# A change to a kernel

A Trainium2 kernel in Tile for eight cores. Each change is traced through the code before it is run; then its result is given, and at the end why.

## The inputs

From the reference program:

~~~python
kernel_name = 'mk_sandwich_d2_jaxref_r4_eda5b8'
~~~

The reference program's inputs, by name, type and shape, before any split over the cores:

~~~text
L0_attn_x: bfloat16 [8, 512, 256]
L0_attn_Wq: bfloat16 [256, 1024]
L0_attn_Wk: bfloat16 [256, 1024]
L0_attn_Wv: bfloat16 [256, 1024]
L0_attn_Wo: bfloat16 [1024, 256]
L0_attn_bo: bfloat16 [256]
L0_ffn_weight: bfloat16 [256, 256]
L0_ffn_disha: bfloat16 [64, 256]
L1_attn_Wq: bfloat16 [256, 256]
L1_attn_bq: bfloat16 [256]
L1_attn_Wk: bfloat16 [2, 256, 256]
L1_attn_bk: bfloat16 [2, 256]
L1_attn_Wv: bfloat16 [2, 256, 256]
L1_attn_bv: bfloat16 [2, 256]
L1_attn_Wo: bfloat16 [256, 256]
L1_attn_bo: bfloat16 [256]
L1_attn_ln_g: bfloat16 [256]
L1_attn_ln_b: bfloat16 [256]
L1_ffn_wg: bfloat16 [64, 256]
L1_ffn_shared_w1: bfloat16 [1536, 256]
L1_ffn_shared_w2: bfloat16 [256, 768]
L1_ffn_expert_w1: bfloat16 [64, 1536, 256]
L1_ffn_expert_w2: bfloat16 [64, 256, 768]
~~~

## The kernel

This version passes the check below.

~~~python
import contextlib
import concourse.bass as bass
import concourse.tile as tile
from concourse import mybir
from concourse.kernels.custom_comms.mesh import tile_mesh_allgather_device, tile_mesh_alltoall_device
AL = mybir.AluOpType
AF = mybir.ActivationFunctionType
BF = mybir.dt.bfloat16
F32 = mybir.dt.float32
I32 = mybir.dt.int32
U32 = mybir.dt.uint32
GROUPS = [list(range(8))]
C8 = ("core_a", "core_b", "hbm")
JOFF = [0, 512, 1024, 896]
def input_shard_spec():
    return {
        "L0_attn_x": (C8, None, None),
        "L1_ffn_expert_w1": (C8, None, None),
        "L1_ffn_expert_w2": (C8, None, None),
    }
def kernel(tc, ins, outs):
    nc = tc.nc
    out = outs[0]
    PE, DVE, ACT, POOL, SP = nc.tensor, nc.vector, nc.scalar, nc.gpsimd, nc.sync
    xall = nc.dram_tensor("xall_d", [4096, 256], BF)
    wexp = nc.dram_tensor("wexp_d", [8, 4096], BF)
    part = nc.dram_tensor("part_d", [4096 + 160, 256], BF)
    with contextlib.ExitStack() as st:
        P = st.enter_context(tc.tile_pool(name="persist", bufs=1))
        W = st.enter_context(tc.tile_pool(name="work", bufs=2))
        xb = P.tile([128, 4, 256], BF, name="xb")
        SP.dma_start(out=xb[:], in_=ins["L0_attn_x"][:, :, :].rearrange("b (j p) c -> p (b j) c", p=128))
        apool_cm = tc.tile_pool(name="attnp", bufs=1)
        A = apool_cm.__enter__()
        wq = A.tile([128, 2, 1024], BF, name="wq")
        wk = A.tile([128, 2, 1024], BF, name="wk")
        wv = A.tile([128, 2, 1024], BF, name="wv")
        wo = A.tile([128, 8, 256], BF, name="wo")
        SP.dma_start(out=wq[:], in_=ins["L0_attn_Wq"][:, :].rearrange("(k p) f -> p k f", p=128))
        SP.dma_start(out=wk[:], in_=ins["L0_attn_Wk"][:, :].rearrange("(k p) f -> p k f", p=128))
        SP.dma_start(out=wv[:], in_=ins["L0_attn_Wv"][:, :].rearrange("(k p) f -> p k f", p=128))
        SP.dma_start(out=wo[:], in_=ins["L0_attn_Wo"][:, :].rearrange("(k p) f -> p k f", p=128))
        ACT.preload_act_table_set("natural_log_exp_and_others")
        eps = P.tile([128, 1], F32, name="eps")
        DVE.memset(eps[:], 1e-5)
        ident = P.tile([128, 128], BF, name="ident")
        DVE.memset(ident[:], 0.0)
        POOL.affine_select(out=ident[:], in_=ident[:], compare_op=AL.not_equal, fill=1.0, base=0, pattern=[[-1, 128]], channel_multiplier=1)
        jf = P.tile([128, 4], F32, name="jf")
        POOL.iota(jf[:], pattern=[[128, 4]], base=0, channel_multiplier=1, allow_small_or_imprecise_dtypes=True)
        fexp = P.tile([128, 4, 16], F32, name="fexp")
        for h in range(16):
            ACT.activation(out=fexp[:, :, h], in_=jf[:], func=AF.Exp, scale=-(2.0 ** (-(h + 1) / 2.0)))
        ones = P.tile([1, 512], BF, name="ones")
        DVE.memset(ones[:], 1.0)
        onec = P.tile([128, 1], BF, name="onec")
        DVE.memset(onec[:], 1.0)
        n512 = P.tile([1, 1], BF, name="n512")
        DVE.memset(n512[:], 512.0)
        rows = P.tile([1, 256 * 6], BF, name="rows")
        rsl = {}
        off = 0
        for nm, n in [("L0_attn_bo", 256), ("L1_attn_bk", 512), ("L1_attn_bv", 512), ("L1_attn_bo", 256)]:
            src = ins[nm]
            src = src[:, :].rearrange("(o a) b -> o (a b)", o=1) if len(src.shape) == 2 else src[:].rearrange("(o a) -> o a", o=1)
            SP.dma_start(out=rows[:, off:off + n], in_=src)
            rsl[nm] = rows[:, off:off + n]
            off += n
        cols = P.tile([128, 3, 2], BF, name="cols")
        with nc.allow_non_contiguous_dma(reason="256 element vectors"):
            for n, nm in enumerate(["L1_attn_ln_b", "L1_attn_ln_g", "L1_attn_bq"]):
                SP.dma_start(out=cols[:, n, :], in_=ins[nm][:].rearrange("(k p) -> p k", p=128), allow_slow_non_contiguous=True)
        dis = P.tile([128, 256], BF, name="dis")
        SP.dma_start(out=dis[0:64, :], in_=ins["L0_ffn_disha"][:, :])
        SP.dma_start(out=dis[64:128, :], in_=ins["L0_ffn_disha"][:, :])
        w1q = P.tile([128, 2, 256], BF, name="w1q")
        SP.dma_start(out=w1q[:], in_=ins["L1_attn_Wq"][:, :].rearrange("(k p) f -> p k f", p=128))
        wkv = P.tile([128, 2, 4, 256], BF, name="wkv")
        for k in range(2):
            SP.dma_start(out=wkv[:, :, k, :], in_=ins["L1_attn_Wk"][k, :, :].rearrange("(k p) f -> p k f", p=128))
            SP.dma_start(out=wkv[:, :, 2 + k, :], in_=ins["L1_attn_Wv"][k, :, :].rearrange("(k p) f -> p k f", p=128))
        w1o = P.tile([128, 2, 256], BF, name="w1o")
        SP.dma_start(out=w1o[:], in_=ins["L1_attn_Wo"][:, :].rearrange("(k p) f -> p k f", p=128))
        fw = P.tile([128, 2, 256], BF, name="fw")
        SP.dma_start_transpose(out=fw[:], in_=ins["L0_ffn_weight"][:, :])
        wgT = P.tile([128, 2, 64], BF, name="wgT")
        SP.dma_start_transpose(out=wgT[:], in_=ins["L1_ffn_wg"][:, :])
        s1T = P.tile([128, 2, 1536], BF, name="s1T")
        SP.dma_start_transpose(out=s1T[:], in_=ins["L1_ffn_shared_w1"][:, :])
        s2T = P.tile([128, 6, 256], BF, name="s2T")
        SP.dma_start_transpose(out=s2T[:], in_=ins["L1_ffn_shared_w2"][:, :])
        e1T = [P.tile([128, 2, 1536], BF, name=f"e1T{e}") for e in range(8)]
        e2T = [P.tile([128, 6, 256], BF, name=f"e2T{e}") for e in range(8)]
        for e in range(8):
            SP.dma_start_transpose(out=e1T[e][:], in_=ins["L1_ffn_expert_w1"][e, :, :])
            SP.dma_start_transpose(out=e2T[e][:], in_=ins["L1_ffn_expert_w2"][e, :, :])
        xr = P.tile([128, 4, 256], F32, name="xr")
        dlt = P.tile([128, 4], F32, name="dlt")
        GRP = ((0, 1), (2, 3))
        def ln_stats(srcs, tagp):
            mv = W.tile([128, 4, 2], F32, name="mv" + tagp, tag="mv", bufs=4)
            lv = W.tile([128, 4], F32, name="lv" + tagp, tag="lv", bufs=4)
            rs = W.tile([128, 4], F32, name="rs" + tagp, tag="rs", bufs=4)
            for g in GRP:
                for i in g:
                    b6 = W.tile([128, 6], F32, name="b6" + tagp, tag="b6", bufs=4)
                    DVE.bn_stats(out=b6[:], in_=srcs[i])
                    DVE.bn_aggr(out=mv[:, i, :], in_=b6[:])
                gs = slice(g[0], g[-1] + 1)
                ACT.activation(out=lv[:, gs], in_=mv[:, gs, 1], func=AF.Ln, bias=eps[:, 0:1])
                ACT.activation(out=rs[:, gs], in_=lv[:, gs], func=AF.Exp, scale=-0.5)
            return mv, rs
        def rsqrt(var, n, tagp):
            w = W.tile([128, 5, 4], F32, name="nr" + tagp, tag="nr", bufs=4)
            v, y, a, b = w[:, 0, 0:n], w[:, 1, 0:n], w[:, 2, 0:n], w[:, 3, 0:n]
            DVE.tensor_scalar(out=v, in0=var, scalar1=1e-5, scalar2=None, op0=AL.add)
            DVE.tensor_scalar(out=a.bitcast(I32), in0=v.bitcast(I32), scalar1=1, scalar2=None, op0=AL.logical_shift_right)
            DVE.tensor_scalar(out=y.bitcast(I32), in0=a.bitcast(I32), scalar1=-1.0, scalar2=float(0x5F3759DF), op0=AL.mult, op1=AL.add)
            for _ in range(3):
                DVE.tensor_tensor(out=a, in0=y, in1=y, op=AL.mult)
                DVE.scalar_tensor_tensor(out=b, in0=a, scalar=-0.5, in1=v, op0=AL.mult, op1=AL.mult)
                DVE.scalar_tensor_tensor(out=y, in0=b, scalar=1.5, in1=y, op0=AL.add, op1=AL.mult)
            return y
        def normalize(dst, srcs, mv, rs):
            for i, s in enumerate(srcs):
                DVE.tensor_scalar(out=dst[i], in0=s, scalar1=mv[:, i, 0:1], scalar2=rs[:, i:i + 1], op0=AL.subtract, op1=AL.mult)
        def residual_ln(ysrcs, tagp, first=False):
            mv, rs = ln_stats(ysrcs, tagp)
            for i, s in enumerate(ysrcs):
                DVE.scalar_tensor_tensor(out=xr[:, i, :], in0=s, scalar=rs[:, i:i + 1], in1=(xb if first else xr)[:, i, :], op0=AL.mult, op1=AL.add)
            if first:
                POOL.tensor_tensor(out=dlt[:], in0=mv[:, :, 0], in1=rs[:], op=AL.mult)
            else:
                dt_ = W.tile([128, 4], F32, name="dt" + tagp, tag="dt")
                POOL.tensor_tensor(out=dt_[:], in0=mv[:, :, 0], in1=rs[:], op=AL.mult)
                POOL.tensor_tensor(out=dlt[:], in0=dlt[:], in1=dt_[:], op=AL.add)
        def ln_x(tagp, src=None):
            srcs = [(src if src is not None else xr)[:, i, :] for i in range(4)]
            mv, rs = ln_stats(srcs, tagp)
            xn = W.tile([128, 4, 256], BF, name="xn" + tagp, tag="xn")
            normalize([xn[:, i, :] for i in range(4)], srcs, mv, rs)
            return xn
        def transp(xn, psp, tagp):
            xT = W.tile([128, 2, 512], BF, name="xT" + tagp, tag="xT")
            for i in range(4):
                pt = psp.tile([128, 2, 128], BF, name="pt" + tagp, tag="g")
                for k in range(2):
                    PE.transpose(pt[:, k, :], xn[:, i, k * 128:(k + 1) * 128], ident[:])
                eng = ACT.copy if i % 2 else DVE.tensor_copy
                eng(out=xT[:, :, i * 128:(i + 1) * 128], in_=pt[:])
            return xT
        bmask = P.tile([128, 128], F32, name="bmask")
        bds = P.tile([128, 128], BF, name="bds")
        iot = P.tile([128, 160], F32, name="iot")
        sval = P.tile([128, 2], F32, name="sval")
        svh = P.tile([128, 2], F32, name="svh")
        pint = P.tile([128, 1], I32, name="pint")
        bint = P.tile([128, 2], I32, name="bint")
        base2 = P.tile([128, 2], BF, name="base2")
        big = P.tile([128, 4], F32, name="big")
        zero = P.tile([128, 1024], BF, name="zero")
        fwe = P.tile([128, 2, 256], BF, name="fwe")
        colf = P.tile([128, 2, 2], F32, name="colf")
        w1og = P.tile([128, 2, 256], BF, name="w1og")
        brow2 = P.tile([1, 256], BF, name="brow2")
        flag = P.tile([1, 1], I32, name="flag")
        slopes = P.tile([128, 16], F32, name="slopes")
        def late_constants(psp):
            for h in range(16):
                POOL.memset(slopes[:, h:h + 1], -(2.0 ** (-(h + 1) / 2.0)))
            POOL.memset(bmask[:], 2.0 ** -20)
            bm3 = bmask[:].rearrange("p (b c) -> p b c", c=16)
            POOL.affine_select(out=bm3, in_=bm3, compare_op=AL.is_ge, fill=0.0, base=0, pattern=[[-16, 8], [0, 16]], channel_multiplier=1)
            POOL.affine_select(out=bm3, in_=bm3, compare_op=AL.is_ge, fill=0.0, base=15, pattern=[[16, 8], [0, 16]], channel_multiplier=-1)
            POOL.memset(bds[:], 1.0)
            POOL.affine_select(out=bds[:], in_=bds[:], compare_op=AL.is_gt, fill=0.0, base=0, pattern=[[1, 128]], channel_multiplier=-1)
            bd3 = bds[:].rearrange("p (b c) -> p b c", c=32)
            POOL.affine_select(out=bd3, in_=bd3, compare_op=AL.is_ge, fill=0.0, base=0, pattern=[[-32, 4], [0, 32]], channel_multiplier=1)
            POOL.iota(iot[:], pattern=[[1, 160]], base=0, channel_multiplier=0, allow_small_or_imprecise_dtypes=True)
            POOL.iota(sval[:], pattern=[[80, 2]], base=0, channel_multiplier=1, allow_small_or_imprecise_dtypes=True)
            POOL.tensor_scalar(out=svh[:], in0=sval[:], scalar1=0.5, scalar2=None, op0=AL.add)
            POOL.iota(pint[:], pattern=[[0, 1]], base=0, channel_multiplier=1)
            DVE.tensor_scalar(out=bint[:, 0:1], in0=pint[:], scalar1=28, scalar2=7, op0=AL.bitwise_and, op1=AL.logical_shift_left)
            DVE.tensor_scalar(out=bint[:, 1:2], in0=pint[:], scalar1=3, scalar2=None, op0=AL.bitwise_and)
            DVE.tensor_copy(out=base2[:], in_=bint[:])
            POOL.memset(big[:], 0.0)
            POOL.affine_select(out=big[:], in_=big[:], compare_op=AL.is_ge, fill=1e6, base=0, pattern=[[-32, 4]], channel_multiplier=1)
            POOL.affine_select(out=big[:], in_=big[:], compare_op=AL.is_ge, fill=1e6, base=31, pattern=[[32, 4]], channel_multiplier=-1)
            POOL.memset(zero[:], 0.0)
            for i in range(8):
                SP.dma_start(out=part[i * 512:(i + 1) * 512, :].rearrange("(p j) c -> p (j c)", p=128), in_=zero[:])
            SP.dma_start(out=part[4096:4256, :], in_=zero[0:40, :].rearrange("p (j c) -> p j c", c=256))
            for k in range(2):
                POOL.tensor_tensor(out=fwe[:, k, :], in0=fw[:, k, :], in1=dis[:], op=AL.add)
            POOL.tensor_copy(out=colf[:], in_=cols[:, 1:3, :])
            for k in range(2):
                POOL.tensor_scalar(out=w1og[:, k, :], in0=w1o[:, k, :], scalar1=colf[:, 0, k:k + 1], scalar2=None, op0=AL.mult)
            pb = psp.tile([1, 256], F32, name="pb", tag="g")
            for k in range(2):
                PE.matmul(pb[:], lhsT=cols[:, 0, k:k + 1], rhs=w1o[:, k, :], start=k == 0, stop=False)
            PE.matmul(pb[:], lhsT=ones[:, 0:1], rhs=rsl["L1_attn_bo"], start=False, stop=True)
            DVE.tensor_copy(out=brow2[:], in_=pb[:])
        with contextlib.ExitStack() as s2:
            psX = s2.enter_context(tc.tile_pool(name="psX", bufs=2, space=bass.MemoryType.PSUM))
            psY = s2.enter_context(tc.tile_pool(name="psY", bufs=1, space=bass.MemoryType.PSUM))
            psG = s2.enter_context(tc.tile_pool(name="psG", bufs=3, space=bass.MemoryType.PSUM))
            xn0 = ln_x("a", src=xb)
            xT0 = transp(xn0, psG, "a")
            vaug = A.tile([128, 4, 16, 66], BF, name="vaug")
            POOL.tensor_copy(out=vaug[:, :, :, 64], in_=fexp[:])
            qT = A.tile([128, 8, 512], BF, name="qT")
            kT = A.tile([128, 8, 512], BF, name="kT")
            oT = A.tile([128, 8, 512], BF, name="oT")
            def vproj(fold, dst):
                for jb in range(4):
                    for hf in range(2):
                        pv = psG.tile([128, 8, 64], F32, name="pvv", tag="g")
                        for k in range(2):
                            PE.matmul(pv[:].rearrange("p a b -> p (a b)"), lhsT=xT0[:, k, jb * 128:(jb + 1) * 128], rhs=wv[:, k, hf * 512:(hf + 1) * 512], start=k == 0, stop=k == 1)
                        d = dst[:, jb, hf * 8:(hf + 1) * 8, 0:64]
                        if fold:
                            DVE.tensor_tensor(out=d, in0=pv[:], in1=fexp[:, jb, hf * 8:(hf + 1) * 8].unsqueeze(2).to_broadcast([128, 8, 64]), op=AL.mult)
                        else:
                            DVE.tensor_copy(out=d, in_=pv[:])
            def proj(m):
                for w_, dst in ((wq, qT), (wk, kT)):
                    pq = psG.tile([128, 512], F32, name="pq", tag="g")
                    for k in range(2):
                        PE.matmul(pq[:], lhsT=w_[:, k, m * 128:(m + 1) * 128], rhs=xT0[:, k, :], start=k == 0, stop=k == 1)
                    DVE.tensor_copy(out=dst[:, m, :], in_=pq[:])
            pts = {}
            def scores(m):
                for hh in range(2):
                    sx = psX.tile([128, 1024], F32, name="sx", tag="x")
                    sy = psY.tile([128, 512], F32, name="sy", tag="y")
                    for jb in (0, 1, 3, 2):
                        n = 512 - 128 * jb
                        dst = sy[:, 0:256] if jb == 2 else sx[:, JOFF[jb]:JOFF[jb] + n]
                        PE.matmul(dst, lhsT=kT[hh * 64:hh * 64 + 64, m, jb * 128:(jb + 1) * 128],
                                  rhs=qT[hh * 64:hh * 64 + 64, m, jb * 128:512], start=True, stop=True)
                    pT = A.tile([128, 1536], BF, name="pT", tag="pT", bufs=6)
                    ACT.activation(out=pT[:, 0:1024], in_=sx[:], func=AF.Exp, scale=0.125)
                    ACT.activation(out=pT[:, 1024:1280], in_=sy[:, 0:256], func=AF.Exp, scale=0.125)
                    v = pT[:].rearrange("p (a b) -> p a b", b=512)[:, :, 0:128]
                    POOL.affine_select(out=v, in_=v, compare_op=AL.is_ge, fill=0.0, base=0, pattern=[[0, 3], [1, 128]], channel_multiplier=-1)
                    v = pT[:, 896:1024]
                    POOL.affine_select(out=v, in_=v, compare_op=AL.is_ge, fill=0.0, base=0, pattern=[[1, 128]], channel_multiplier=-1)
                    pts[2 * m + hh] = pT
            def pvmm(m):
                o = A.tile([128, 4, 2, 64], BF, name="o", tag="o", bufs=3)
                for hh in range(2):
                    h = 2 * m + hh
                    pv = psG.tile([128, 4, 65], F32, name="pv", tag="g")
                    for ib in range(4):
                        for jb in range(ib + 1):
                            o_ = JOFF[jb] + (ib - jb) * 128
                            PE.matmul(pv[:, ib, :], lhsT=pts[h][:, o_:o_ + 128], rhs=vaug[:, jb, h, 0:65], start=jb == 0, stop=jb == ib)
                    rec = W.tile([128, 4], F32, name="rec", tag="rec", bufs=4)
                    DVE.reciprocal(out=rec[:], in_=pv[:, :, 64])
                    DVE.tensor_tensor(out=o[:, :, hh, :], in0=pv[:, :, 0:64], in1=rec[:].unsqueeze(2).to_broadcast([128, 4, 64]), op=AL.mult)
                return o
            def otr(m, o):
                pt = psG.tile([128, 4, 128], BF, name="pto", tag="g")
                for ib in range(4):
                    PE.transpose(pt[:, ib, :], o[:, ib, :, :].rearrange("p a b -> p (a b)"), ident[:])
                DVE.tensor_copy(out=oT[:, m, :], in_=pt[:].rearrange("p a b -> p (a b)"))
            def bound_flag():
                sq = A.tile([64, 2, 2, 512], BF, name="sq")
                ss = A.tile([64, 32], F32, name="ssq")
                for n, w_ in enumerate((wq, wk)):
                    for hf in range(2):
                        pg = psG.tile([64, 8, 64], F32, name="pgr", tag="g")
                        for h in range(8):
                            cs = slice((hf * 8 + h) * 64, (hf * 8 + h + 1) * 64)
                            for k in range(2):
                                PE.matmul(pg[:, h, :], lhsT=w_[:, k, cs], rhs=w_[:, k, cs], start=k == 0, stop=k == 1)
                        ACT.activation(out=sq[:, n, hf, :], in_=pg[:].rearrange("p a b -> p (a b)"), func=AF.Square)
                p1 = psG.tile([64, 32], F32, name="pf1", tag="g")
                for n in range(32):
                    PE.matmul(p1[:, n:n + 1], lhsT=sq[:].rearrange("p a b c -> p (a b c)")[:, n * 64:(n + 1) * 64], rhs=onec[0:64, :], start=True, stop=True)
                ACT.copy(out=ss[:], in_=p1[:])
                onef = A.tile([64, 1], F32, name="onef")
                POOL.memset(onef[:], 1.0)
                pf = psG.tile([1, 32], F32, name="pfl", tag="g")
                PE.matmul(pf[:], lhsT=onef[:], rhs=ss[:], start=True, stop=True)
                fr = A.tile([1, 64], F32, name="fr")
                DVE.tensor_copy(out=fr[:, 0:32], in_=pf[:])
                DVE.tensor_tensor(out=fr[:, 32:48], in0=fr[:, 0:16], in1=fr[:, 16:32], op=AL.mult)
                DVE.tensor_reduce(out=fr[:, 48:49], in_=fr[:, 32:48], axis=mybir.AxisListType.X, op=AL.max)
                DVE.tensor_scalar(out=flag[:], in0=fr[:, 48:49], scalar1=16.0, scalar2=None, op0=AL.is_gt)
            def exact_softmax():
                vproj(False, vaug)
                jrow = A.tile([128, 512], F32, name="jrow")
                POOL.iota(jrow[:], pattern=[[1, 512]], base=0, channel_multiplier=0, allow_small_or_imprecise_dtypes=True)
                qf, kf, of = (t[:].rearrange("p a b -> p (a b)") for t in (qT, kT, oT))
                vf = vaug[:].rearrange("p j h c -> p j (h c)")
                with tc.For_i(0, 8, 1) as m:
                    qk = A.tile([128, 1536], BF, name="qk", tag="pT", bufs=6)
                    DVE.tensor_copy(out=qk[:, 0:512], in_=qf[:, bass.ds(m * 512, 512)])
                    DVE.tensor_copy(out=qk[:, 512:1024], in_=kf[:, bass.ds(m * 512, 512)])
                    vm = A.tile([128, 4, 132], BF, name="vm")
                    DVE.tensor_copy(out=vm[:], in_=vf[:, :, bass.ds(m * 132, 132)])
                    o = A.tile([128, 4, 2, 64], BF, name="o", tag="o", bufs=3)
                    for hh in range(2):
                        hp = slice(hh * 64, hh * 64 + 64)
                        for ib in range(4):
                            n = (ib + 1) * 128
                            s_ = psG.tile([128, 512], F32, name="sl", tag="g")
                            PE.matmul(s_[:, 0:n], lhsT=qk[hp, ib * 128:n], rhs=qk[hp, 512:512 + n], start=True, stop=True)
                            sc = A.tile([128, 512], F32, name="sc", tag="sc", bufs=2)
                            DVE.tensor_scalar(out=sc[:, 0:n], in0=jrow[:, 0:n], scalar1=slopes[:, bass.ds(m * 2 + hh, 1)], scalar2=None, op0=AL.mult)
                            DVE.scalar_tensor_tensor(out=sc[:, 0:n], in0=s_[:, 0:n], scalar=0.125, in1=sc[:, 0:n], op0=AL.mult, op1=AL.add)
                            POOL.affine_select(out=sc[:, n - 128:n], in_=sc[:, n - 128:n], compare_op=AL.is_ge, fill=-1e30, base=0, pattern=[[-1, 128]], channel_multiplier=1)
                            md = A.tile([128, 4], F32, name="md", tag="md", bufs=2)
                            DVE.tensor_reduce(out=md[:, 0:1], in_=sc[:, 0:n], axis=mybir.AxisListType.X, op=AL.max)
                            DVE.tensor_scalar(out=md[:, 1:2], in0=md[:, 0:1], scalar1=-1.0, scalar2=None, op0=AL.mult)
                            pe = A.tile([128, 512], BF, name="pe", tag="pe", bufs=2)
                            ACT.activation(out=pe[:, 0:n], in_=sc[:, 0:n], func=AF.Exp, bias=md[:, 1:2])
                            DVE.tensor_reduce(out=md[:, 2:3], in_=pe[:, 0:n], axis=mybir.AxisListType.X, op=AL.add)
                            DVE.reciprocal(out=md[:, 3:4], in_=md[:, 2:3])
                            tp = psG.tile([128, 4, 128], BF, name="tp", tag="g")
                            for jb in range(ib + 1):
                                PE.transpose(tp[:, jb, :], pe[:, jb * 128:(jb + 1) * 128], ident[:])
                            ts = A.tile([128, 4, 128], BF, name="ts", tag="ts", bufs=2)
                            DVE.tensor_copy(out=ts[:, 0:ib + 1, :], in_=tp[:, 0:ib + 1, :])
                            pv = psG.tile([128, 64], F32, name="pvs", tag="g")
                            for jb in range(ib + 1):
                                PE.matmul(pv[:], lhsT=ts[:, jb, :], rhs=vm[:, jb, hh * 66:hh * 66 + 64], start=jb == 0, stop=jb == ib)
                            DVE.tensor_scalar(out=o[:, ib, hh, :], in0=pv[:], scalar1=md[:, 3:4], scalar2=None, op0=AL.mult)
                    pt = psG.tile([128, 4, 128], BF, name="ptx", tag="g")
                    for ib in range(4):
                        PE.transpose(pt[:, ib, :], o[:, ib, :, :].rearrange("p a b -> p (a b)"), ident[:])
                    DVE.tensor_copy(out=of[:, bass.ds(m * 512, 512)], in_=pt[:].rearrange("p a b -> p (a b)"))
            proj(0)
            scores(0)
            proj(1)
            vproj(True, vaug)
            for m in range(8):
                if m < 7:
                    scores(m + 1)
                if m < 6:
                    proj(m + 2)
                otr(m, pvmm(m))
                if m == 0:
                    bound_flag()
                if m == 5:
                    fl = nc.values_load(flag[:], engines=(mybir.EngineType.Pool, mybir.EngineType.Activation, mybir.EngineType.PE, mybir.EngineType.DVE, mybir.EngineType.SP), min_val=0, max_val=1)
                if m == 2:
                    late_constants(psG)
            with tc.If(fl > 0, preferred_fallthrough_block=False):
                exact_softmax()
        def tokmm(lhs, rhs, nk, psp, brow=None, tagp=""):
            ys = []
            for i in range(4):
                py = psp.tile([128, 256], F32, name="py" + tagp, tag="y", bufs=4)
                for k in range(nk):
                    PE.matmul(py[:], lhsT=lhs(k, i), rhs=rhs(k), start=k == 0, stop=(k == nk - 1 and brow is None))
                if brow is not None:
                    PE.matmul(py[:], lhsT=ones[:, 0:128], rhs=brow, start=False, stop=True)
                ys.append(py[:])
            return ys
        with tc.tile_pool(name="psM", bufs=4, space=bass.MemoryType.PSUM) as psM:
            ys = tokmm(lambda k, i: oT[:, k, i * 128:(i + 1) * 128], lambda k: wo[:, k, :], 8, psM, rsl["L0_attn_bo"], "o")
            residual_ln(ys, "o", first=True)
            apool_cm.__exit__(None, None, None)
            lpool_cm = tc.tile_pool(name="l1p", bufs=1)
            L = lpool_cm.__enter__()
            xn1 = ln_x("f")
            xT1 = transp(xn1, psM, "f")
            ys = tokmm(lambda k, i: xT1[:, k, i * 128:(i + 1) * 128], lambda k: fwe[:, k, :], 2, psM, None, "f")
            residual_ln(ys, "f")
            xn2 = ln_x("l")
            pG = psM.tile([128, 2, 256], F32, name="pG", tag="g")
            psc = psM.tile([128, 2], F32, name="psc", tag="g")
            psr = psM.tile([1, 256], F32, name="psr", tag="g")
            for mc in range(2):
                for i in range(4):
                    PE.matmul(pG[:, mc, :], lhsT=xn2[:, i, mc * 128:(mc + 1) * 128], rhs=xn2[:, i, :], start=i == 0, stop=i == 3)
            for mc in range(2):
                for i in range(4):
                    PE.matmul(psc[:, mc:mc + 1], lhsT=xn2[:, i, mc * 128:(mc + 1) * 128], rhs=onec[:], start=i == 0, stop=i == 3)
            for i in range(4):
                PE.matmul(psr[:], lhsT=onec[:], rhs=xn2[:, i, :], start=i == 0, stop=i == 3)
            G = L.tile([128, 2, 256], BF, name="G")
            DVE.tensor_copy(out=G[:], in_=pG[:])
            scol = L.tile([128, 2], BF, name="scol")
            ACT.copy(out=scol[:], in_=psc[:])
            srow = L.tile([1, 256], BF, name="srow")
            ACT.copy(out=srow[:], in_=psr[:])
            bk, bv = rsl["L1_attn_bk"], rsl["L1_attn_bv"]
            T = L.tile([128, 2, 2, 256], BF, name="T")
            for mc in range(2):
                pT_ = psM.tile([128, 512], F32, name="pT_", tag="g")
                for kc in range(2):
                    PE.matmul(pT_[:], lhsT=G[:, kc, mc * 128:(mc + 1) * 128], rhs=wkv[:, kc, 2:4, :].rearrange("p a b -> p (a b)"), start=kc == 0, stop=False)
                PE.matmul(pT_[:], lhsT=srow[:, mc * 128:(mc + 1) * 128], rhs=bv, start=False, stop=True)
                DVE.tensor_tensor(out=T[:, mc, :, :], in0=pT_[:].rearrange("p (a b) -> p a b", b=256), in1=G[:, mc, :].unsqueeze(1).to_broadcast([128, 2, 256]), op=AL.add)
            pu = psM.tile([1, 512], F32, name="pu", tag="g")
            for kc in range(2):
                PE.matmul(pu[:], lhsT=scol[:, kc:kc + 1], rhs=wkv[:, kc, 2:4, :].rearrange("p a b -> p (a b)"), start=kc == 0, stop=False)
            PE.matmul(pu[:], lhsT=n512[:], rhs=bv, start=False, stop=True)
            u = L.tile([1, 2, 256], BF, name="u")
            DVE.tensor_tensor(out=u[:], in0=pu[:].rearrange("p (a b) -> p a b", b=256), in1=srow[:].unsqueeze(1).to_broadcast([1, 2, 256]), op=AL.add)
            xT2 = transp(xn2, psM, "l")
            q1T = L.tile([128, 2, 512], BF, name="q1T")
            for d in range(2):
                pq = psM.tile([128, 512], F32, name="pq1", tag="g")
                for k in range(2):
                    PE.matmul(pq[:], lhsT=w1q[:, k, d * 128:(d + 1) * 128], rhs=xT2[:, k, :], start=k == 0, stop=k == 1)
                DVE.scalar_tensor_tensor(out=q1T[:, d, :], in0=pq[:], scalar=colf[:, 1, d:d + 1], in1=xT2[:, d, :], op0=AL.add, op1=AL.add)
            stt = L.tile([128, 2, 128], BF, name="stt")
            for d in range(2):
                pss = psM.tile([128, 2, 128], F32, name="pss", tag="g")
                ds = slice(d * 128, (d + 1) * 128)
                for kk in range(2):
                    for kc in range(2):
                        PE.matmul(pss[:, kk, :], lhsT=wkv[:, kc, kk, ds], rhs=T[:, kc, kk, ds], start=kc == 0, stop=False)
                    PE.matmul(pss[:, kk, :], lhsT=ident[:], rhs=T[:, d, kk, ds], start=False, stop=False)
                    PE.matmul(pss[:, kk, :], lhsT=bk[:, kk * 256 + d * 128:kk * 256 + (d + 1) * 128], rhs=u[:, kk, ds], start=False, stop=True)
                s0 = W.tile([128, 128], F32, name="s0", tag="s0")
                DVE.tensor_tensor(out=s0[:], in0=pss[:, 0, :], in1=bmask[:], op=AL.mult)
                DVE.tensor_tensor(out=stt[:, d, :], in0=s0[:], in1=pss[:, 1, :], op=AL.mult)
            los = []
            for i in range(4):
                po = psM.tile([128, 256], F32, name="po", tag="y", bufs=4)
                for d in range(2):
                    PE.matmul(po[:, d * 128:(d + 1) * 128], lhsT=q1T[:, d, i * 128:(i + 1) * 128], rhs=stt[:, d, :], start=True, stop=True)
                los.append(po[:])
            mv, rs = ln_stats(los, "li")
            lon = W.tile([128, 4, 256], BF, name="lon", tag="xn")
            normalize([lon[:, i, :] for i in range(4)], los, mv, rs)
            loT = transp(lon, psM, "lo")
            ys = tokmm(lambda k, i: loT[:, k, i * 128:(i + 1) * 128], lambda k: w1og[:, k, :], 2, psM, brow2[:], "l")
            residual_ln(ys, "l")
            xn3 = ln_x("m")
            tile_mesh_allgather_device(tc, xall[:, :].rearrange("(r p j) c -> (r p) (j c)", p=128, j=4), xn3[:].rearrange("p j c -> p (j c)"),
                                       "R p f -> S (R p) f", replica_groups=GROUPS)
            for i in range(4):
                POOL.tensor_scalar(out=xr[:, i, :], in0=xr[:, i, :], scalar1=dlt[:, i:i + 1], scalar2=None, op0=AL.subtract)
            xT3 = transp(xn3, psM, "m")
            pl = psM.tile([128, 4, 64], F32, name="pl", tag="g")
            for i in range(4):
                for k in range(2):
                    PE.matmul(pl[:, i, :], lhsT=xT3[:, k, i * 128:(i + 1) * 128], rhs=wgT[:, k, :], start=k == 0, stop=k == 1)
            lg = L.tile([128, 4, 64], F32, name="lg")
            DVE.tensor_copy(out=lg[:], in_=pl[:])
            m8 = L.tile([128, 4, 8], F32, name="m8")
            lr = L.tile([128, 4, 64], F32, name="lr")
            for i in range(4):
                DVE.max(out=m8[:, i, :], in_=lg[:, i, :])
                DVE.match_replace(out=lr[:, i, :], in_to_replace=m8[:, i, :], in_values=lg[:, i, :], imm_value=-3.0e38)
            msk = L.tile([128, 4, 64], F32, name="msk")
            DVE.tensor_tensor(out=msk[:], in0=lr[:], in1=lg[:], op=AL.not_equal)
            ex = L.tile([128, 4, 64], F32, name="ex")
            DVE.tensor_tensor(out=ex[:], in0=lg[:], in1=m8[:, :, 0:1].to_broadcast([128, 4, 64]), op=AL.subtract)
            ACT.activation(out=ex[:], in_=ex[:], func=AF.Exp)
            we = L.tile([128, 4, 64], F32, name="we")
            DVE.tensor_tensor(out=we[:], in0=ex[:], in1=msk[:], op=AL.mult)
            sm = P.tile([128, 2, 4], F32, name="sm")
            DVE.tensor_reduce(out=sm[:, 0, :], in_=we[:], axis=mybir.AxisListType.X, op=AL.add)
            DVE.tensor_reduce(out=sm[:, 1, :], in_=ex[:], axis=mybir.AxisListType.X, op=AL.add)
            den = P.tile([128, 4], F32, name="den")
            DVE.scalar_tensor_tensor(out=den[:], in0=sm[:, 1, :], scalar=1.1920929e-07, in1=sm[:, 0, :], op0=AL.mult, op1=AL.max)
            DVE.reciprocal(out=den[:], in_=den[:])
            DVE.tensor_tensor(out=we[:], in0=we[:], in1=den[:].unsqueeze(2).to_broadcast([128, 4, 64]), op=AL.mult)
            wgt = L.tile([128, 4, 64], BF, name="wgt")
            DVE.scalar_tensor_tensor(out=wgt[:], in0=we[:], scalar=1e-30, in1=msk[:], op0=AL.max, op1=AL.mult)
            pw = psM.tile([64, 4, 128], BF, name="pw", tag="g")
            for i in range(4):
                PE.transpose(pw[:, i, :], wgt[:, i, :], ident[:])
            wTs = L.tile([64, 512], BF, name="wTs")
            DVE.tensor_copy(out=wTs[:], in_=pw[:].rearrange("p a b -> p (a b)"))
            tile_mesh_alltoall_device(tc, wexp[:, :].rearrange("e (r t) -> e r t", r=8), wTs[:], "R (S e) t -> S e R t", replica_groups=GROUPS)
        lpool_cm.__exit__(None, None, None)
        with contextlib.ExitStack() as s3:
            M = s3.enter_context(tc.tile_pool(name="moe", bufs=1))
            psT = s3.enter_context(tc.tile_pool(name="psT", bufs=1, space=bass.MemoryType.PSUM))
            psR = s3.enter_context(tc.tile_pool(name="psR", bufs=6, space=bass.MemoryType.PSUM))
            psum_y = [psT.tile([128, 2, 256], F32, name=f"psy{i}") for i in range(2)]
            rt = M.tile([128, 2, 256], BF, name="rt")
            ACT.dma_start(out=rt[:, :, 128:256], in_=wexp[:, :].rearrange("(h e) (t c) -> (e t) h c", h=2, c=128))
            msk2 = M.tile([128, 2, 128], F32, name="msk2")
            DVE.tensor_scalar(out=msk2[:], in0=rt[:, :, 128:256], scalar1=0.0, scalar2=None, op0=AL.is_gt)
            inc = M.tile([128, 2, 128], F32, name="inc")
            for h in range(2):
                DVE.tensor_tensor_scan(out=inc[:, h, :], data0=msk2[:, h, :], data1=zero[:, 0:128], initial=0.0, op0=AL.add, op1=AL.add)
            tot = M.tile([128, 2], BF, name="tot")
            DVE.tensor_copy(out=tot[:], in_=inc[:, :, 127])
            pst = psR.tile([128, 2], F32, name="pst", tag="b")
            PE.matmul(pst[:], lhsT=bds[:], rhs=tot[:], start=True, stop=True)
            se = M.tile([128, 2, 2], F32, name="se")
            DVE.tensor_copy(out=se[:, 0, :], in_=pst[:])
            DVE.tensor_tensor(out=se[:, 1, :], in0=pst[:], in1=tot[:], op=AL.add)
            sb = M.tile([128, 2, 4], F32, name="sb")
            ohx = M.tile([128, 2, 4, 160], BF, name="ohx")
            cnt = M.tile([80, 8, 2], F32, name="cnt")
            acc = M.tile([80, 8], F32, name="acc")
            wsl = M.tile([80, 16], F32, name="wsl")
            gf = M.tile([80, 8, 2], F32, name="gf")
            gidx = M.tile([80, 16], U32, name="gidx")
            sidx = M.tile([80, 16], U32, name="sidx")
            sv2 = M.tile([80, 2], F32, name="sv2")
            DVE.tensor_scalar(out=sv2[:], in0=sval[0:80, :], scalar1=3584.0, scalar2=None, op0=AL.add)
            inv = M.tile([80, 8, 2], F32, name="inv")
            xg = M.tile([80, 16, 256], BF, name="xg")
            def gather(ix):
                POOL.indirect_dma_start(out=xg[:, ix, :], out_offset=None, in_=xall[:, :],
                                        in_offset=bass.IndirectOffsetOnAxis(ap=gidx[:, ix:ix + 1], axis=0))
            for h in range(2):
                hs4 = slice(h * 4, h * 4 + 4)
                DVE.tensor_scalar(out=rt[:, h, 0:128], in0=inc[:, h, :], scalar1=se[:, 0, h:h + 1], scalar2=255.0, op0=AL.add, op1=AL.min)
                DVE.tensor_scalar(out=sb[:, h, :], in0=big[:], scalar1=se[:, 0, h:h + 1], scalar2=None, op0=AL.add)
                tmp = M.tile([128, 160], F32, name="ohtmp", tag="ohtmp", bufs=2)
                DVE.tensor_scalar(out=tmp[:], in0=iot[:], scalar1=se[:, 1, h:h + 1], scalar2=None, op0=AL.is_lt)
                for e4 in range(4):
                    DVE.scalar_tensor_tensor(out=ohx[:, h, e4, :], in0=iot[:], scalar=sb[:, h, e4:e4 + 1], in1=tmp[:], op0=AL.is_ge, op1=AL.mult)
                pbase = psR.tile([80, 4, 2, 2], F32, name="pbase", tag="b")
                for e4 in range(4):
                    for hh in range(2):
                        PE.matmul(pbase[:, e4, hh, :], lhsT=ohx[:, h, e4, hh * 80:hh * 80 + 80], rhs=base2[:], start=True, stop=True)
                bsb = M.tile([80, 4, 2], F32, name="bsb", tag="bsb", bufs=2)
                DVE.tensor_reduce(out=bsb[:], in_=pbase[:], axis=mybir.AxisListType.X, op=AL.add)
                pws = {}
                for e4 in range(4):
                    for hh in range(2):
                        e = h * 4 + e4
                        pa = psR.tile([80, 256], F32, name="pa", tag="b")
                        PE.matmul(pa[:], lhsT=ohx[:, h, e4, hh * 80:hh * 80 + 80], rhs=rt[:, h, :], start=True, stop=True)
                        if hh == 0:
                            jk = M.tile([80, 128], F32, name="junk", tag="junk", bufs=2)
                            DVE.tensor_scalar(out=jk[:], in0=pa[:, 0:128], scalar1=sval[0:80, hh:hh + 1], scalar2=0.0, op0=AL.is_le, op1=AL.add, accum_out=cnt[:, e, hh:hh + 1])
                        else:
                            jk = M.tile([80, 128], F32, name="junka", tag="junka", bufs=2)
                            ACT.activation(out=jk[:], in_=pa[:, 0:128], func=AF.Sign, scale=-1.0, bias=svh[0:80, hh:hh + 1], accum_out=acc[:, e:e + 1])
                            DVE.tensor_scalar(out=cnt[:, e, 1:2], in0=acc[:, e:e + 1], scalar1=0.5, scalar2=64.0, op0=AL.mult, op1=AL.add)
                        jk = M.tile([80, 128], F32, name="junk", tag="junk", bufs=2)
                        DVE.scalar_tensor_tensor(out=jk[:], in0=iot[0:80, 0:128], scalar=cnt[:, e, hh:hh + 1], in1=pa[:, 128:256], op0=AL.is_equal, op1=AL.mult, accum_out=wsl[:, 2 * e + hh:2 * e + hh + 1])
                DVE.scalar_tensor_tensor(out=gf[:, hs4, :], in0=cnt[:, hs4, :], scalar=4.0, in1=bsb[:], op0=AL.mult, op1=AL.add)
                i8 = slice(h * 8, h * 8 + 8)
                DVE.tensor_copy(out=gidx[:, i8], in_=gf[:, hs4, :].rearrange("p a b -> p (a b)"))
                DVE.scalar_tensor_tensor(out=inv[:, hs4, :], in0=cnt[:, hs4, :], scalar=128.0, in1=sv2[:].unsqueeze(1).to_broadcast([80, 4, 2]), op0=AL.is_ge, op1=AL.mult)
                DVE.tensor_tensor(out=sidx[:, i8], in0=gf[:, hs4, :].rearrange("p a b -> p (a b)"), in1=inv[:, hs4, :].rearrange("p a b -> p (a b)"), op=AL.add)
                if h == 0:
                    for ix in range(6):
                        gather(ix)
            def ffn_act(pa_, pb_, dst, n):
                sl = M.tile([128, 512], F32, name="sl", tag="sl", bufs=3)
                ACT.activation(out=sl[:, 0:n], in_=pb_, func=AF.Silu)
                DVE.tensor_tensor(out=dst, in0=pa_, in1=sl[:, 0:n], op=AL.mult)
            hs = M.tile([128, 6, 512], BF, name="hs")
            def shared_up(f):
                ph = []
                for g in range(2):
                    p_ = psR.tile([128, 512], F32, name="phs", tag="b")
                    for k in range(2):
                        PE.matmul(p_[:], lhsT=s1T[:, k, (g * 6 + f) * 128:(g * 6 + f + 1) * 128], rhs=xT3[:, k, :], start=k == 0, stop=k == 1)
                    ph.append(p_)
                ffn_act(ph[0][:], ph[1][:], hs[:, f, :], 512)
            def shared_down():
                for i in range(2):
                    PE.matmul(psum_y[i][:].rearrange("p a b -> p (a b)"), lhsT=zero[:, 0:128], rhs=zero[:, 0:512], start=True, stop=False)
                for i in range(4):
                    for f in range(6):
                        PE.matmul(psum_y[i // 2][:, i % 2, :], lhsT=hs[:, f, i * 128:(i + 1) * 128], rhs=s2T[:, f, :], start=False, stop=False)
            for e in range(8):
                xgT = M.tile([128, 2, 160], BF, name="xgT", tag="xgT", bufs=3)
                pt = psR.tile([128, 2, 160], BF, name="ptg", tag="b")
                for hh in range(2):
                    for k in range(2):
                        PE.transpose(pt[:, k, hh * 80:(hh + 1) * 80], xg[:, 2 * e + hh, k * 128:(k + 1) * 128], ident[0:80, 0:80])
                DVE.tensor_copy(out=xgT[:], in_=pt[:])
                ha = M.tile([128, 6, 160], BF, name="ha", tag="ha", bufs=2)
                for fg in range(2):
                    ph = []
                    for g in range(2):
                        p_ = psR.tile([128, 3, 160], F32, name="phe", tag="b")
                        for f in range(3):
                            fo = (g * 6 + fg * 3 + f) * 128
                            for k in range(2):
                                PE.matmul(p_[:, f, :], lhsT=e1T[e][:, k, fo:fo + 128], rhs=xgT[:, k, :], start=k == 0, stop=k == 1)
                        ph.append(p_)
                    ffn_act(ph[0][:].rearrange("p a b -> p (a b)"), ph[1][:].rearrange("p a b -> p (a b)"), ha[:, fg * 3:fg * 3 + 3, :].rearrange("p a b -> p (a b)"), 480)
                for hh in range(2):
                    if 2 * e + 6 + hh < 16:
                        gather(2 * e + 6 + hh)
                prev = None
                for hh in range(2):
                    ix = 2 * e + hh
                    p_ = psR.tile([80, 256], F32, name="pye", tag="b")
                    for f in range(6):
                        PE.matmul(p_[:], lhsT=ha[:, f, hh * 80:(hh + 1) * 80], rhs=e2T[e][:, f, :], start=f == 0, stop=f == 5)
                    ye = M.tile([80, 256], BF, name="ye", tag="ye", bufs=4)
                    ACT.activation(out=ye[:], in_=p_[:], func=AF.Copy, scale=wsl[:, ix:ix + 1])
                    sc = POOL.indirect_dma_start(out=part[:, :], out_offset=bass.IndirectOffsetOnAxis(ap=sidx[:, ix:ix + 1], axis=0),
                                                 in_=ye[:], in_offset=None, compute_op=AL.add)
                    if prev is not None:
                        tc.declare_no_dep(sc.ins, prev.ins, reason="two halves of one expert's slots name different tokens")
                    prev = sc
                if e < 6:
                    shared_up(e)
                elif e == 6:
                    shared_down()
            recv = [M.tile([128, 8, 256], BF, name=f"recv{j}") for j in range(4)]
            pj = part[0:4096, :].rearrange("(r p j) c -> j (r p) c", p=128, j=4)
            with tc.collective(replica_groups=GROUPS, shared_outs=[r[:] for r in recv], sems=4) as cc:
                incs = [cc.remote_dma_broadcast_einops(recv[j][:], pj[j], remote_sem=cc.sems[j], rearrange="R (S p) f -> S p R f") for j in range(4)]
                for j in range(4):
                    cc.wait_inc(cc.sems[j], incs[j], acquire=[recv[j][:]])
            for i in range(4):
                for r in range(8):
                    PE.matmul(psum_y[i // 2][:, i % 2, :], lhsT=ident[:], rhs=recv[i][:, r, :], start=False, stop=i % 2 == 1 and r == 7)
            mvz = M.tile([128, 4, 2], F32, name="mvz")
            xo = []
            for i in range(4):
                y = psum_y[i // 2][:, i % 2, :]
                b6 = W.tile([128, 6], F32, name="b6z", tag="b6", bufs=4)
                DVE.bn_stats(out=b6[:], in_=y)
                DVE.bn_aggr(out=mvz[:, i, :], in_=b6[:])
                rz = rsqrt(mvz[:, i, 1:2], 1, "z")
                t = W.tile([128, 256], F32, name="tz", tag="tz", bufs=2)
                DVE.tensor_scalar(out=t[:], in0=y, scalar1=mvz[:, i, 0:1], scalar2=rz, op0=AL.subtract, op1=AL.mult)
                o_ = M.tile([128, 256], BF, name=f"xo{i}")
                DVE.tensor_tensor(out=o_[:], in0=t[:], in1=xr[:, i, :], op=AL.add)
                xo.append(o_)
            every = [M.tile([128, 8, 256], BF, name=f"every{j}") for j in range(4)]
            with tc.collective(replica_groups=GROUPS, shared_outs=[v[:] for v in every], sems=4) as cc:
                incs = [cc.remote_dma_broadcast_einops(every[j][:], xo[j][:], remote_sem=cc.sems[j], repeat="R p f -> S p R f") for j in range(4)]
                for j in range(4):
                    cc.wait_inc(cc.sems[j], incs[j], acquire=[every[j][:]])
            oj = out[:, :, :].rearrange("r (j p) c -> j p r c", p=128)
            for j in range(4):
                (SP if j % 2 else ACT).dma_start(out=oj[j], in_=every[j][:])
~~~

## The check

Each version is built for the chip and then run in the instruction-level simulator with its race detector on. The run must end, and the outputs must be finite and agree with the reference within bounds. A version can fail by a data race, a semaphore race, a deadlock, NaN or inf, wrong values, a read of memory that it has not written, or a refusal by the build. The simulator fills memory that was never written with NaN and refuses most reads of bytes that still belong to an earlier tile. Tile gives a tile its slot at its first write; tiles of one tag take their slots in the order in which the code first writes them, while other ready work may be reordered; a deadlock over slots is found when the kernel is built.

## Change 1, to the kernel above

~~~diff
--- before.py
+++ after.py
@@ -287,7 +287,7 @@
                 DVE.tensor_copy(out=fr[:, 0:32], in_=pf[:])
                 DVE.tensor_tensor(out=fr[:, 32:48], in0=fr[:, 0:16], in1=fr[:, 16:32], op=AL.mult)
                 DVE.tensor_reduce(out=fr[:, 48:49], in_=fr[:, 32:48], axis=mybir.AxisListType.X, op=AL.max)
-                DVE.tensor_scalar(out=flag[:], in0=fr[:, 48:49], scalar1=16.0, scalar2=None, op0=AL.is_gt)
+                DVE.tensor_scalar(out=flag[:], in0=fr[:, 48:49], scalar1=0.0, scalar2=None, op0=AL.is_gt)
             def exact_softmax():
                 vproj(False, vaug)
                 jrow = A.tile([128, 512], F32, name="jrow")
@@ -344,7 +344,8 @@
                 if m == 0:
                     bound_flag()
                 if m == 5:
-                    fl = nc.values_load(flag[:], engines=(mybir.EngineType.Pool, mybir.EngineType.Activation, mybir.EngineType.PE, mybir.EngineType.DVE, mybir.EngineType.SP), min_val=0, max_val=1)
+                    with tc.high_priority(offset=600):
+                        fl = nc.values_load(flag[:], engines=(mybir.EngineType.Pool, mybir.EngineType.Activation, mybir.EngineType.PE, mybir.EngineType.DVE, mybir.EngineType.SP), min_val=0, max_val=1)
                 if m == 2:
                     late_constants(psG)
             with tc.If(fl > 0, preferred_fallthrough_block=False):
~~~

### Trace

1. Hunks in order.
 - Hunk 1: `flag` is now `fr[:, 48:49]` compared `is_gt` with 0.0 instead of 16.0. It touches `flag` [1,1] I32 in `persist`, and the run-time choice of `tc.If(fl > 0, ...)`.
 - Hunk 2: the `values_load` of `flag` on five engines goes under `tc.high_priority(offset=600)`. No tile, bank, tag or shape changes.

2. Which value does `flag` take? `fr[:, 0:32]` is the ones-column sum of `ss`, and `ss` holds column sums of `sq`, which are squares of Gram entries of `wq` and `wk`. Products of q and k sums fill `fr[:, 32:48]`, and the max goes to column 48. For random weights each product is positive, so `is_gt 0.0` gives 1. The value stays inside `min_val=0, max_val=1`. The branch that 16.0 guarded is therefore entered on every core.

3. Can the raised load read `flag` too early? The writer is the `DVE.tensor_scalar(out=flag[:], ...)` in `bound_flag()`, traced at m=0; the load is traced at m=5. Priority changes the choice among ready work, while the tracked read-after-write on `flag` remains. Engines may stall earlier at the load, but the work that produces `flag` precedes it in any order that respects that dependency. `fl` is assigned inside the `with` and used after it, which Python allows. The Trainium skill does not say anything about `high_priority`; nothing printed makes the call illegal.

4. Now `exact_softmax()` runs for real. First `vproj(False, vaug)`: for jb 0..3 and hf 0..1 it writes `dst[:, jb, hf*8:(hf+1)*8, 0:64]`. Inputs `xT0` and `wv` are whole. The earlier `pvmm` reads of `vaug` are tracked, so the overwrite is ordered after them. `jrow` is written by iota over all 512 columns.

5. Loop, m=0: `qk` takes q in 0:512 and k in 512:1024; columns 1024:1536 stay unwritten and are not read. m=3 reads `qf` at 1536..2047; m=7 reads 3584..4095, the end of 8*512. All of it was written by `proj`.

6. Next line: `DVE.tensor_copy(out=vm[:], in_=vf[:, :, bass.ds(m * 132, 132)])`. `vf` flattens (h c) with c = 66. At m=0 the range 0..131 covers heads 0 and 1 whole; at m=3 it is 396..527; at m=7 it is 924..1055, the last element of 16*66. So bounds hold. But who writes each column? Columns 0:64 come from `vproj`. Column 64 comes from `POOL.tensor_copy(out=vaug[:, :, :, 64], in_=fexp[:])`. Column 65 has no writer anywhere: no memset of `vaug` exists. In the m=0 range, offsets 65 and 131 are such columns, for each of four jb and 128 partitions.

7. Did the fast path already read column 65? `pvmm` uses `vaug[:, jb, h, 0:65]`, which ends at 64. So the copy into `vm` is the first read of those bytes, and it happens only with the branch taken. `attnp` has bufs=1 and `vaug` is its only tile of that tag, so no write from another tile view supplies them. The simulator holds NaN there, and the copy carries it into `vm` columns 65 and 131.

8. Does that NaN reach the result? The matmul takes `vm[:, jb, hh * 66:hh * 66 + 64]`, i.e. 0..63 or 66..129, so the pad is not consumed. The numbers would survive, yet the read itself is of memory never written, which the check names as a failure.

9. The remaining branch, briefly. ib=0: n=128, `s_[:, 0:128]` written and read; ib=2: n=384; ib=3: n=512, one 2 KiB bank of fp32. `lhsT=qk[hp, ib*128:n]` is 128 wide. `sc` adds `slopes[:, m*2+hh]` times j; all 16 slopes are written in `late_constants` at m=2, and m=7, hh=1 uses index 15. The sign matches `fexp`. Masking uses -1e30, and exp after subtracting the max is finite, with the diagonal kept. `tp` and `ts` are read only to ib+1. `o` is filled for four ib and two hh before the transposes. The values agree with the reference formula.

10. Weighing: the load move looks harmless and the arithmetic is sound. The one fault is met on the first trip of the loop, on every schedule: the 132-wide copy over two unwritten pad columns. Since the pad never enters a matmul, a pass remains possible if only consumed NaN counts. Forecast: failure by a read of never-written memory.

Verdict before the run: it reads memory that it has not written, or goes out of bounds (chance of passing: 40 in 100).

### Result

The version read memory that it had not written, or went out of bounds.

~~~text
concourse.bass_interp.WorkerFailure: Worker process crashed during simulation: 1 (exit code 1), 2 (exit code 1), 3 (exit code 1), 4 (exit code 1), 5 (exit code 1), 6 (exit code 1), 7 (exit code 1), 8 (exit code 1)
Worker 1 raised RuntimeError: Attempt to read data for sbuf tensor vaug_275 (id: 71) accessed memory that's partially uninitialized
(The other workers' errors are in this exception's `raised`, and on stderr.)
~~~

## Trying a fix

Steps 6 to 8 found this fault: the message's `vaug_275` is `vaug`, whose column 65 no line writes, and the 132-wide copy into `vm` reads it once hunk 1 enters the branch. A repair can write that pad; doing so inside `exact_softmax()` leaves the fast path alone.

~~~diff
--- before.py
+++ after.py
@@ -291,4 +291,5 @@
             def exact_softmax():
                 vproj(False, vaug)
+                DVE.memset(vaug[:, :, :, 65], 0.0)
                 jrow = A.tile([128, 512], F32, name="jrow")
                 POOL.iota(jrow[:], pattern=[[1, 512]], base=0, channel_multiplier=0, allow_small_or_imprecise_dtypes=True)
~~~

With column 65 set for all four blocks and sixteen heads before the loop, columns 0:64, 64 and 65 of `vaug` all have writers, so every 132-wide slice is whole. No tile or tag is added. The remaining risk is that the rest of the branch, which now runs past its third copy for the first time, hides a second fault in its loop or its values; the ranges recounted there are all written before they are read. Chance of passing: 85 in 100.

The patched version passed the check.

The patched version passed with the branch taken, so the run confirms the cause and bears out the values of the branch's later lines; it was not run on a chip. The patch removes the refused read by giving the pad a writer, and gives up nothing of the change, at the price of one strided `DVE.memset` in the branch. No matmul takes the pad, so the patch changes no result and only satisfies the check. Copying 64 columns per head into `vm` would also serve.

## Why change 1 failed

The rule is the check's: a `tensor_copy` may not read memory that no line has written, whether or not the bytes are used later. In the kernel before the change only the untaken branch protected the copy, since `pvmm` stops at `0:65`.

A chip would not be harmed by this read: the matmul takes `hh * 66:hh * 66 + 64`, columns 0 to 63 and 66 to 129, so the copied pad is never consumed.

The trace in hindsight. Steps 6 and 7 decided it, and the result settles the doubt left open in step 10: the simulator stops at the read itself, before any matmul takes `vm`. Step 7 is wrong in one point: the copy does not carry NaN into `vm`, because the simulator refuses its read of `vaug`. Step 2 assumed random weights and positive products; the message bears out that the branch ran. Step 9 was reasoning only when written; the patched version's pass, with the threshold still 0.0, bears out that the branch's values agree with the reference within the bounds. The load under `tc.high_priority(offset=600)` stayed in the patched version and raised no fault.

To carry over. When a change makes a guarded fallback run for the first time, compare every column its bulk copies read with the columns written before the copy on that path, padding included.
